# Relation-typed graph attention with edge softmax, output projection and layer norm

A Trainium2 kernel in Tile, and a series of changes to it. Each change is traced through the code, then its result is given.

`windowed_path` builds a key/value table and the first rows of a query table in DRAM, then walks 196 groups of 512 destination-sorted edges in one step loop under `tc.manual_schedule()`. Group g has its logits computed in step g, and its values weighted 16 to 19 steps later, in step `at_k[g]`, once the per-block maxima are known. Key and value rows wait in a ring of `kvs_` buffers filled by indirect DMAs on the GpSimd queue, while the `hold` pool keeps each group's one-hot matrix `hot` and logits `lg`. Groups 3, 6, 9, 12 and 15 (`XG`) get rows of x instead, from which TensorE computes their keys and values. Tile orders readers and writers as the code lists them, so which group a buffer holds depends on the place of each call in the loop; `general_path` serves inputs that fail the checks.

## The inputs

The reference program's inputs, by name, type and shape:

~~~text
x: float32 [3125, 128]
src: int32 [100000]
dst: int32 [100000]
edge_type_5: int32 [100000]
L0_gnn_W_Q: float32 [5, 8, 128, 16]
L0_gnn_W_K: float32 [5, 8, 128, 16]
L0_gnn_W_V: float32 [5, 8, 128, 16]
L0_gnn_attn_bias: float32 [5, 8]
L0_gnn_out_proj_w: float32 [128, 128]
L0_gnn_out_proj_b: float32 [128]
L0_gnn_ln_gamma: float32 [128]
L0_gnn_ln_beta: float32 [128]
~~~

## The kernel

This version passes the check below. Parts that the changes do not touch are left out, as marked.

~~~python
from contextlib import ExitStack
import concourse.bass as bass
import concourse.tile as tile
from concourse import mybir
from concourse._compat import with_exitstack
from concourse.masks import make_identity
F32 = mybir.dt.float32
BF16 = mybir.dt.bfloat16
I32 = mybir.dt.int32
AF = mybir.ActivationFunctionType
ALU = mybir.AluOpType
AX = mybir.AxisListType
PSUM = bass.MemoryType.PSUM
DRAM = bass.MemoryType.DRAM
P = 128
N = 3125
NT = 25
NP = NT * P
R = 5
HEADS = 8
HD = 16
H = 128
E = 100000
C = 782
EP = P * C
NROW = R * NP
QW = H + HEADS
KVW = 2 * H
SW = H + 2 * HEADS
J = 34
NG = C // J
LN_EPS = 1e-5
BIG = 1e30
NEG4 = -4e9
GE = 512
T = GE // P
NGR = -(-E // GE)
HG = 99
HR = NGR - HG
GP = NGR * GE
WN = 25
WR = WN * R
CATCH_UP = ()
RH = 3
D = 64
LW = HEADS + 1
PW = H + HEADS
FAR = 4000
AHEAD = 3
LAG = 8
LAG_H = 7
HALVED = 0
SR = 250
NSR = E // SR
SB = P * E // N // SR
SPAD = 5
XG = range(3, 16, 3)
QB = 3
KVB = 23
HELD = 21
KVA = 9
@with_exitstack
def gnn_kernel(
    ctx: ExitStack,
    tc: tile.TileContext,
    x: bass.AP,
    src: bass.AP,
    dst: bass.AP,
    edge_type: bass.AP,
    w_q: bass.AP,
    w_k: bass.AP,
    w_v: bass.AP,
    attn_bias: bass.AP,
    out_w: bass.AP,
    out_b: bass.AP,
    gamma: bass.AP,
    beta: bass.AP,
    out: bass.AP,
):
    nc = tc.nc
    flag = ctx.enter_context(tc.tile_pool(name="flag", bufs=1))
    n_bad_i = flag.tile([1, 1], I32, name="n_bad_i")
    with tc.manual_schedule():
        windowed_path(
            tc, n_bad_i, x, src, dst, edge_type, w_q, w_k, w_v, attn_bias, out_w, out_b,
            gamma, beta, out,
        )
    n_bad = nc.values_load(n_bad_i[0:1, 0:1], min_val=0, max_val=1 << 22)
    with tc.If(n_bad > 0):
        general_path(
            tc, x, src, dst, edge_type, w_q, w_k, w_v, attn_bias, out_w, out_b, gamma, beta, out
        )
def slack(n):
    n = min(n, N)
    e = E * n / N
    return int(5.0 * max(e * (1 - e / E), 0.0) ** 0.5) + 16 if 0 < n < N else 0
def full_at(n, more=0):
    last = E // N * n + slack(n) + more
    return -(-min(E, last) // GE) - 1 if n < N else NGR - 1
def block_of(g, ends=tuple(P * (b + 1) for b in range(NT))):
    return min(
        b for b, n in enumerate(ends)
        if n >= N or E // N * n - slack(n) >= min(E, (g + 1) * GE)
    )
NF = NT - 1 - HALVED
MB = [(P * b, P * (b + 1), None) for b in range(NF)]
for b in range(NF, NT):
    MB += [(n, min(n + P // 2, N), b) for n in range(P * b, min(P * (b + 1), N), P // 2)]
MEND = tuple(n for _, n, _ in MB)
NM = len(MB)
def windowed_path(
    tc, n_bad_i, x, src, dst, edge_type, w_q, w_k, w_v, attn_bias, out_w, out_b, gamma, beta, out
):
    nc = tc.nc
    ctx = ExitStack()
    const = ctx.enter_context(tc.tile_pool(name="const", bufs=1))
    dram = ctx.enter_context(tc.tile_pool(name="dram", bufs=1, space=DRAM))
    kv_d = dram.tile([((NT - 1) * P + 64) * R, KVW], F32, name="kv_d")
    q_d = dram.tile([NP * R, 3 * H], BF16, name="q_d")
    m_d = dram.tile([NP * R, 3 * HEADS], BF16, name="m_d")
    lg_d = dram.tile([GP, LW], F32, name="lg_d")
    key_d = dram.tile([NGR, GE], BF16, name="key_d")
    def keep(name, shape, dt=F32):
        return const.tile(shape, dt, name=name)
# ... lines 125 to 129 left out
    first5 = keep("first5", [1, NGR], I32)
    start_i = keep("start_i", [P, NM], I32)
    deg = keep("deg", [P, NM])
    bias_h = keep("bias_h", [P, R, HEADS // 2])
    oT = keep("oT", [P, N + WN])
# ... lines 135 to 140 left out
    wkv = keep("wkv", [P, R, 2, H])
    xi = keep("xi", [P, len(XG), T], I32)
    kvs_ = {}
    def buffers(those):
        for i in those:
            kvs_[i] = ctx.enter_context(tc.tile_pool(name=f"kvp{i}", bufs=1)).tile(
                [P, T, KVW], F32, name=f"kv{i}"
            )
    at_once = [*(g for g in range(5) if g not in XG), *XG]
    buffers(at_once)
    ahead = ctx.enter_context(tc.tile_pool(name="ahead", bufs=3))
    pre = ExitStack()
    load = pre.enter_context(tc.tile_pool(name="load", bufs=1))
    pps = pre.enter_context(tc.tile_pool(name="pps", bufs=1, space=PSUM))
    work = pre.enter_context(tc.tile_pool(name="work", bufs=2))
    full = (NT - 1) * P
    xn = load.tile([P, NT, H], F32, name="xn")
    nc.vector.memset(xn[:, NT - 1, :], 0.0)
    nc.sync.dma_start(xn[:, :4, :], x[: 4 * P].rearrange("(i p) h -> p i h", p=P))
    nc.sync.dma_start(
        xi,
        src[: (NGR - 1) * GE].rearrange("(g p t) -> p g t", p=P, t=T)[
            :, XG.start : XG.stop : XG.step, :
        ],
    )
    fr = load.tile([1, NGR + NSR], I32, name="fr")
# ... lines 167 to 177 left out
    wn = load.tile([3 * R * HEADS, H * HD], F32, name="wn")
# ... lines 179 to 187 left out
    lr = load.tile([1, NGR], I32, name="lr")
# ... lines 189 to 194 left out
    base = load.tile([HG, 2], I32, name="base")
    ident = keep("ident", [P, P])
    make_identity(nc, ident)
    def iota(name, pattern, n, base=0, mult=0, dt=F32, pool=const):
        t = pool.tile([P, n], dt, name=name)
        nc.gpsimd.iota(
            t, pattern=pattern, base=base, channel_multiplier=mult,
            allow_small_or_imprecise_dtypes=True,
        )
        return t
    node = iota("node", [[P, NT]], NT, mult=1)
    row_of = iota("row_of", [[0, 1]], 1, mult=1)
# ... lines 207 to 220 left out
    nextp = load.tile([P, P], F32, name="nextp")
    nc.vector.tensor_scalar(nextp, step, -1.0, None, op0=ALU.is_equal)
    wrap = load.tile([P, P], F32, name="wrap")
# ... lines 224 to 229 left out
    off = load.tile([1, NT], F32, name="off")
    cap = load.tile([P, NM], F32, name="cap")
# ... lines 232 to 235 left out
    off_h = load.tile([P, NT], F32, name="off_h")
    for b in range(NF, NT - 1):
        nc.gpsimd.memset(off_h[:, b : b + 1], float(slack(P * b + P // 2)))
    warm = load.tile([1, 1], F32, name="warm")
    nc.scalar.copy(warm, eps_t[0:1, :])
    for n in range(8):
        busy = pps.tile([P, 4, P], F32, name="busy", tag="pr", bufs=4)
# ... lines 243 to 247 left out
    for d0 in range(0, HD, 4):
        wp = pps.tile([P, 4, 3, R, HEADS], F32, name="wp", tag="wp", bufs=2)
# ... lines 250 to 257 left out
    def load_rows(name, a, pad):
        t = load.tile([HG, 2, GE], I32, name=name)
# ... lines 260 to 267 left out
        )
        return t
    dst_r = load_rows("dst_r", dst, FAR)
    typ_r = load_rows("typ_r", edge_type, 0)
    src_r = load_rows("src_r", src, 0)
    firsts = load.tile([P, (NT + 2) * SB], F32, name="firsts")
    nc.vector.memset(firsts[:, :SPAD], -1.0)
    nc.vector.memset(firsts[:, SPAD + NSR :], float(FAR))
    frf = load.tile([1, NGR + NSR], F32, name="frf")
    def begins():
        nc.vector.tensor_copy(frf, fr)
        fp = pps.tile([P, NSR], F32, name="fp", tag="tr", bufs=2)
        nc.tensor.matmul(fp, ones[0:1, :], frf[:, NGR:], start=True, stop=True)
        nc.vector.tensor_copy(firsts[:, SPAD : SPAD + NSR], fp)
    nodes = load.tile([1, NGR - 1], F32, name="nodes")
    def windows_a():
        nc.vector.tensor_copy(first, frf[:, :NGR])
        nc.vector.tensor_scalar_mul(first5, frf[:, :NGR], float(R))
        nc.vector.tensor_tensor(
            nodes, frf[:, 1:NGR], frf[:, : NGR - 1], op=ALU.subtract
        )
    def windows_b():
        fp = pps.tile([P, NGR - 1], F32, name="fp", tag="tr", bufs=2)
        nc.tensor.matmul(fp, ones[0:1, :], nodes, start=True, stop=True)
        shift = load.tile([P, NGR - 1], F32, name="shift")
        nc.vector.tensor_scalar(shift, fp, float(R), row_of, op0=ALU.mult, op1=ALU.subtract)
        nc.vector.tensor_tensor(
            carried[:, 1:, :], shift[:, :, None].to_broadcast([P, NGR - 1, R]),
            less_r[:, None, :].to_broadcast([P, NGR - 1, R]), op=ALU.is_equal,
        )
    grp = load.tile([P, NT], F32, name="grp")
    grp_i = load.tile([P, NT], I32, name="grp_i")
    nodeh = load.tile([P, NT], F32, name="nodeh")
    nc.vector.tensor_scalar_add(nodeh, node, -0.5)
    into = load.tile([P, NT], F32, name="into")
    live = {}
    def window(g, table, engine):
        return nc.values_load(
            table[0:1, g : g + 1],
            engines=[engine],
            min_val=0,
            max_val=(N - 1) * (R if table is first5 else 1),
            skip_runtime_bounds_check_because="destinations are nodes",
        )
    SPE, ACTE = mybir.EngineType.SP, mybir.EngineType.Activation
    def fetch_keys(g):
        kt = ahead.tile([P, T, P], BF16, name="kt")
        nc.sync.dma_start(kt.rearrange("w t p -> w (t p)"), key_d[g].partition_broadcast(P))
        live["kt", g] = kt
    def fetch_q(g):
        qw = ahead.tile([P, 3, H], BF16, name="qw")
        f = window(g, first5, SPE)
        nc.sync.dma_start(qw.rearrange("w s h -> w (s h)"), q_d[bass.ds(f, P), :])
        live["qw", g] = qw
    kept = {}
    def turn(b):
        tp = pps.tile([P, P], F32, name="tp", tag="tr", bufs=2)
        nc.tensor.transpose(tp, xn[:, b, :], ident)
        if b < QB:
            kept[b] = xT = load.tile([P, P], F32, name=f"xT{b}")
        else:
            xT = work.tile([P, P], F32, name="xT", bufs=4)
        nc.vector.tensor_copy(xT, tp)
        return xT
    def table(b, xT):
        n_ = P if b < NT - 1 else 64
        kvs = work.tile([P, R * 2, H], F32, name="kvs", bufs=3)
        wf = wkv.rearrange("h r s c -> h (r s) c")
        for n, (c0, c1) in enumerate(((0, 4), (4, 8), (8, 10))):
            pr = pps.tile([P, 4, H], F32, name="pr", tag="pr", bufs=4)
# ... lines 338 to 348 left out
    def rows_of():
        less = load.tile([P, NT, 3, SB], F32, name="less")
# ... lines 351 to 360 left out
    def in_row(b):
        dr = work.tile([P, SR], I32, name="dr", bufs=8)
        nc.gpsimd.indirect_dma_start(
            out=dr, out_offset=None, in_=dst.rearrange("(g i) -> g i", i=SR),
            in_offset=bass.IndirectOffsetOnAxis(ap=grp_i[:, b : b + 1], axis=0),
        )
        return dr
    def count(b, dr):
        sign = work.tile([P, SR], F32, name="sign")
        nc.scalar.activation(
            sign, dr, AF.Sign, bias=nodeh[:, b : b + 1], scale=-1.0,
            accum_out=into[:, b : b + 1],
        )
    kvrow = load.tile([HG, 2, GE], F32, name="kvrow")
    keyr = load.tile([HG, 2, GE], F32, name="keyr")
    typr = load.tile([HG, 2, GE], F32, name="typr")
    def keys_a():
        nc.vector.tensor_copy(base, dst_r[:, :, 0])
        basef = load.tile([HG, 2], F32, name="basef")
        nc.vector.tensor_copy(basef, base)
        for s in range(2):
            nc.vector.tensor_scalar(
                keyr[:, s, :], dst_r[:, s, :], basef[:, s : s + 1], float(R),
                op0=ALU.subtract, op1=ALU.mult,
            )
    def keys_b():
        nc.vector.tensor_tensor(keyr, keyr, typ_r, op=ALU.add)
        keyb = load.tile([HG, 2, T, P], BF16, name="keyb")
        nc.vector.tensor_copy(keyb, keyr.rearrange("g s (p t) -> g s t p", t=T))
        nc.scalar.dma_start(key_d[:HG, :], keyb[:, 0].rearrange("g t p -> g (t p)"))
        for p0, p1 in ((0, HR - 1), (HR - 1, HR)):
            nc.scalar.dma_start(
                key_d[HG + p0 : HG + p1, :], keyb[p0:p1, 1].rearrange("g t p -> g (t p)")
            )
    def keys_c():
        nc.vector.scalar_tensor_tensor(
            kvrow.rearrange("g s i -> g (s i)"), src_r.rearrange("g s i -> g (s i)"), float(R),
            typ_r.rearrange("g s i -> g (s i)"), op0=ALU.mult, op1=ALU.add,
        )
        nc.scalar.activation(typr, typ_r, AF.Identity, bias=1.0)
    def along(a, s, put):
        ep = pps.tile([P, T, HG], F32, name="ep", tag="wp", bufs=2)
        for t in range(T):
            nc.tensor.transpose(ep[:, t, :], a[:, s, t::T], ident[:HG, :HG])
        n = HR if s else HG
        put(ep[:, :, :n], slice(s * HG, s * HG + n))
    def put_idx(ep, g):
        nc.vector.tensor_copy(idx[:, :, g], ep)
    def put_key(ep, g):
        nc.scalar.mul(nkey[:, :, g], ep, -1.0)
    def put_typ(ep, g):
        nc.scalar.copy(typ1[:, :, g], ep)
    def sorted_rows():
        srt = load.tile([HG, 2, GE], BF16, name="srt")
        nc.vector.tensor_tensor(
            srt[:, :, : GE - 1], dst_r[:, :, : GE - 1], dst_r[:, :, 1:], op=ALU.is_gt
        )
        nc.vector.tensor_reduce(vio[:HG, 0:1], srt[:, :, : GE - 1], AX.XY, ALU.add)
    def sorted_ends():
        lrf = load.tile([1, 2, NGR], F32, name="lrf")
# ... lines 421 to 430 left out
    begin = load.tile([P, NT + 1], F32, name="begin")
    degs = load.tile([P, NT], F32, name="degs")
    def starts():
# ... lines 434 to 439 left out
        endp = pps.tile([P, NT], F32, name="endp", tag="tr", bufs=2)
# ... lines 441 to 444 left out
    def halves():
        hp = pps.tile([P, 2, 2, NT - NF], F32, name="hp", tag="tr", bufs=2)
        for h in range(2):
            twice = load.tile([P, 2, P // 2], F32, name=f"twice{h}")
# ... lines 449 to 451 left out
            for i, a in enumerate((begin[:, NF:NT], degs[:, NF:])):
# ... lines 453 to 455 left out
                )
        n = NM - NF
        for i, to in enumerate((start_i, deg)):
            for h in range(2):
# ... lines 460 to 468 left out
    def checks():
        many = load.tile([P, NT], F32, name="many")
# ... lines 471 to 473 left out
        dev = load.tile([1, 2, NT], F32, name="dev")
# ... lines 475 to 478 left out
        if NF < NT - 1:
            half = slice(P // 2, P // 2 + 1)
            devh = load.tile([P, 2, NT - 1 - NF], F32, name="devh")
# ... lines 482 to 490 left out
        dsum = load.tile([1, 1], F32, name="dsum")
        nc.vector.tensor_reduce(dsum, dev[:, 0, :], AX.X, ALU.add)
        nc.vector.tensor_tensor(vio[0:1, 2:3], vio[0:1, 2:3], dsum, op=ALU.add)
        vp = pps.tile([P, 4], F32, name="vp", tag="tr", bufs=2)
# ... lines 495 to 497 left out
    ow = load.tile([P, H], F32, name="ow")
    def small_loads():
        nc.scalar.dma_start(beta_t, beta.partition_broadcast(P))
        nc.scalar.dma_start(gamma_t, gamma.partition_broadcast(P))
        nc.scalar.dma_start(ow, out_w)
        nc.scalar.dma_start(bias4, attn_bias.partition_broadcast(P))
        nc.scalar.dma_start(lift, out_b.rearrange("(o h) -> o h", o=1))
    def small():
# ... lines 506 to 512 left out
        op_ = pps.tile([P, P], F32, name="op_", tag="tr", bufs=2)
        nc.tensor.transpose(op_, ow, ident)
        nc.scalar.copy(out_wT, op_)
    def first_queries(b):
        q3 = work.tile([P, R, 3, H], BF16, name="q3s", bufs=QB)
        parts = []
        for c0, c1 in ((0, 3), (3, R)):
            pr = pps.tile([P, 4, H], F32, name="pr", tag="pr", bufs=4)[:, : c1 - c0, :]
            nc.tensor.matmul(pr, kept[b], wq[:, c0:c1, :], start=True, stop=True)
            nc.scalar.copy(q3[:, c0:c1, 0, :], pr)
            rem = work.tile([P, 3, H], F32, name="rem", bufs=2)[:, : c1 - c0, :]
# ... lines 524 to 532 left out
    def no_maxima():
        nc.scalar.dma_start(
            m_d.rearrange("(p a) c -> p (a c)", p=P), oT.bitcast(BF16)[:, : NT * R * 3 * HEADS]
        )
    side = {
        0: [begins],
        1: [rows_of],
        2: [windows_a],
        3: [windows_b],
        4: [keys_a],
        5: [keys_c],
        6: [lambda: along(kvrow, 0, put_idx)],
        7: [lambda: along(kvrow, 1, put_idx)],
        8: [keys_b],
        9: [small_loads],
        10: [lambda: along(keyr, 0, put_key)],
        11: [lambda: along(keyr, 1, put_key)],
        12: [lambda: along(typr, 0, put_typ)],
        13: [lambda: along(typr, 1, put_typ)],
        14: [no_maxima],
        15: [sorted_rows],
        17: [sorted_ends],
    }
    for i, g in enumerate(XG):
        for t in range(T):
            nc.gpsimd.indirect_dma_start(
                out=kvs_[g][:, t, H:], out_offset=None, in_=x[:, :],
                in_offset=bass.IndirectOffsetOnAxis(ap=xi[:, i, t : t + 1], axis=0),
            )
    rows, counted = {}, 0
    xT = {b: turn(b) for b in range(2)}
    for b in range(NT):
        if b + 2 < NT:
            xT[b + 2] = turn(b + 2)
        table(b, xT.pop(b))
        for f in side.get(b, ()):
            f()
        while b >= 1 and len(rows) < NT and len(rows) - counted < 8:
            rows[len(rows)] = in_row(len(rows))
        if b >= 3:
            count(counted, rows[counted])
            counted += 1
    first_queries(0)
    for g in range(3):
        fetch_keys(g)
    for g in range(3):
        fetch_q(g)
    while counted < NT:
        count(counted, rows[counted])
        counted += 1
    for b in range(1, QB):
        first_queries(b)
    small()
    starts()
    halves()
    checks()
    pre.close()
    ps = ctx.enter_context(tc.tile_pool(name="ps", bufs=2, space=PSUM))
    buffers(i for i in range(KVB) if i not in at_once)
    hold = ctx.enter_context(tc.tile_pool(name="hold", bufs=HELD))
    flow = ctx.enter_context(tc.tile_pool(name="flow", bufs=2))
    late_flow = ctx.enter_context(tc.tile_pool(name="late_flow", bufs=2))
    def gather(g):
        if g in XG:
            return
        kv = kvs_[g % KVB]
        for t in range(T):
            nc.gpsimd.indirect_dma_start(
                out=kv[:, t, :], out_offset=None, in_=kv_d[:, :],
                in_offset=bass.IndirectOffsetOnAxis(ap=idx[:, t, g : g + 1], axis=0),
            )
    def fetch_x(name, b):
        n = min(P, N - b * P)
        xb = flow.tile([P, H], F32, name=name, bufs=2 if name == "xq" else 3)
        if n < P:
            nc.vector.memset(xb, 0.0)
        nc.sync.dma_start(xb[:n], x[b * P : b * P + n, :])
        live[name, b] = xb
    def turn_q(b):
        tp = ps.tile([P, P], F32, name="tp", tag="fin", bufs=1)
        nc.tensor.transpose(tp, live.pop(("xq", b)), ident)
        live["tp"] = tp
    def turned(b):
        live["xT", b] = xT = flow.tile([P, P], F32, name="xTq", bufs=1)
        nc.scalar.copy(xT, live.pop("tp"))
        live["q3", b] = flow.tile([P, R, 3, H], BF16, name="q3", bufs=1)
    def queries(b, c0, c1):
        pr = ps.tile([P, c1 - c0, H], F32, name="prq", tag="fin", bufs=1)
        nc.tensor.matmul(pr, live["xT", b], wq[:, c0:c1, :], start=True, stop=True)
        live["pr"] = pr, live["q3", b][:, c0:c1], c1 - c0
    def first_part():
        pr, q3, n = live["pr"]
        nc.scalar.copy(q3[:, :, 0, :], pr)
    def remainder():
        pr, q3, n = live.pop("pr")
        rem = flow.tile([P, 3, H], F32, name="rem", bufs=1)
        nc.vector.tensor_tensor(rem[:, :n], pr, q3[:, :, 0, :], op=ALU.subtract)
        live["rem"] = rem[:, :n], q3
    def second_part():
        rem, q3 = live["rem"]
        nc.scalar.copy(q3[:, :, 1, :], rem)
    def third_part():
        rem, q3 = live.pop("rem")
        nc.vector.tensor_tensor(q3[:, :, 2, :], rem, q3[:, :, 1, :], op=ALU.subtract)
    def store_q(b):
        live.pop(("xT", b))
        nc.sync.dma_start(
            q_d[b * P * R : (b + 1) * P * R, :].rearrange("(p r) c -> p (r c)", r=R),
            live.pop(("q3", b)).rearrange("p r s h -> p (r s h)"),
        )
    def fetch_types(g):
        tr = ahead.tile([P, GE], I32, name="tr", bufs=1)
        nc.sync.dma_start(tr, edge_type[g * GE : (g + 1) * GE].partition_broadcast(P))
        live["tr", g] = tr
    def turn_x(g):
        xe = kvs_[g % KVB][:, :, H:]
        tx = ps.tile([P, T, P], F32, name="tx", tag="me")
        for t in range(T):
            nc.tensor.transpose(tx[:, t, :], xe[:, t, :], ident)
        live["tx", g] = tx
    def by_relation(g):
        tr, tx = live.pop(("tr", g)), live.pop(("tx", g))
        xm = late_flow.tile([P, R, T, P], F32, name="xm", tag="wl", bufs=1)
        for r in range(R):
            nc.vector.scalar_tensor_tensor(
                xm[:, r], tr.rearrange("h (p t) -> h t p", t=T), float(r), tx,
                op0=ALU.is_equal, op1=ALU.mult,
            )
        live["xm", g] = xm
    def products(g, t0):
        xm = live["xm", g]
        pk = ps.tile([P, 2, KVW], F32, name="pk", tag="me")
# ... lines 665 to 673 left out
    def put_kv(g, t0):
        nc.scalar.copy(kvs_[g % KVB][:, t0 : t0 + 2, :], live.pop(("pk", g, t0)))
    def spot(g):
        hot = hold.tile([WR, T, P], BF16, name="hot")
        nc.vector.tensor_scalar(hot, live.pop(("kt", g))[:WR], row_of[:WR], None, op0=ALU.is_equal)
        live["hot", g] = hot
    def spread_q(g):
        hot, qw = live["hot", g], live.pop(("qw", g))
        qe = ps.tile([P, T, H], F32, name="qe")
        for t in range(T):
            for s in range(3):
                nc.tensor.matmul(
                    qe[:, t, :], hot[:, t, :], qw[:WR, s, :], start=(s == 0), stop=(s == 2)
                )
        live["qe", g] = qe
    def types(g):
        lg = hold.tile([P, T, LW], F32, name="lg")
        nc.scalar.copy(lg[:, :, HEADS], typ1[:, :, g])
        live["lg", g] = lg
    def logits(g):
        kv, lg = kvs_[g % KVB], live["lg", g]
        prod = flow.tile([P, T, H], F32, name="prod", bufs=1)
        nc.vector.tensor_tensor(prod, kv[:, :, :H], live.pop(("qe", g)), op=ALU.mult)
        nc.vector.tensor_reduce(
            lg[:, :, :HEADS], prod.rearrange("p t (k d) -> p t k d", d=HD), AX.X, ALU.add
        )
    def store_logits(g):
        nc.sync.dma_start(
            lg_d[g * GE : (g + 1) * GE, :].rearrange("(p t) c -> p (t c)", t=T),
            live["lg", g].rearrange("p t c -> p (t c)"),
        )
    def maxima_load(b):
        ell = late_flow.tile([P, D, LW], F32, name="ell", bufs=1)
        nc.gpsimd.indirect_dma_start(
            out=ell.rearrange("p s c -> p (s c)"), out_offset=None,
            in_=lg_d[: (full_at(MEND[b], D) + 1) * GE, :],
            in_offset=bass.IndirectOffsetOnAxis(ap=start_i[:, b : b + 1], axis=0),
        )
        live["ell", b] = ell
    def maxima(b, c0, c1):
        whole = MB[b][2] is None
        nh = HEADS if whole else HEADS // 2
        if c0 == 0:
            ell = live.pop(("ell", b))
            by_head = ps.tile([P, HEADS, D], F32, name="by_head", bufs=1)[:, :nh]
# ... lines 719 to 726 left out
            mine = late_flow.tile([P, D], F32, name="mine", bufs=1)
# ... lines 728 to 730 left out
            mx = late_flow.tile([P, R, HEADS], F32, name="mx", bufs=1)
# ... lines 732 to 735 left out
        shut = late_flow.tile([P, R, D], F32, name="shut", bufs=1)
# ... lines 737 to 740 left out
        wl = late_flow.tile([P, RH * HEADS, D], F32, name="wl", tag="wl", bufs=1)
# ... lines 742 to 749 left out
        if c1 < R:
            return
        live.pop(("max", b))
        bias = bias4 if whole else bias_h
        nc.vector.tensor_tensor(mx, mx, bias, op=ALU.add)
        nc.vector.scalar_tensor_tensor(mx, mx, NEG4, bias, op0=ALU.max, op1=ALU.subtract)
        m3 = late_flow.tile([P, R, 2, 3, HEADS // 2], BF16, name="m3")
# ... lines 757 to 764 left out
        live["m3", b] = m3
    def store_m(b):
        n0, n1, part = MB[b]
        m3 = live.pop(("m3", b))
        to = m_d[n0 * R : (n0 + (P if part is None else P // 2)) * R, :]
        if part is None:
            nc.sync.dma_start(
                to.rearrange("(p r) c -> p (r c)", r=R), m3.rearrange("p r h s k -> p (r h s k)")
            )
        else:
            to = to.rearrange("(p r) (h c) -> h p r c", r=R, h=2)
            for h in range(2):
                nc.sync.dma_start(
                    to[h],
                    m3[h * P // 2 : (h + 1) * P // 2, :, 0].rearrange("p r s k -> p r (s k)"),
                )
    def fetch_m(g):
        mw = late_flow.tile([P, 2, 3, HEADS // 2], BF16, name="mw", bufs=4)
        f = window(g, first5, SPE)
        nc.sync.dma_start(mw.rearrange("w h s k -> w (h s k)"), m_d[bass.ds(f, P), :])
        live["mw", g] = mw
    def spread_m(g, times):
        me = ps.tile([P, T, times, 2, HEADS // 2], F32, name="me", tag="me")
# ... lines 788 to 796 left out
    def less_max(g):
        mde = live["mde", g]
        nc.vector.tensor_tensor(mde, live.pop(("lg", g))[:, :, :HEADS], mde, op=ALU.subtract)
    def exps(g):
        mde = live["mde", g]
        nc.scalar.activation(mde, mde, AF.Exp, scale=0.25)
    def weigh(g):
        wv, kv = late_flow.tile([P, T, PW], F32, name="wv"), kvs_[g % KVB]
        live["wv", g] = wv
        nc.vector.tensor_tensor(
            wv[:, :, :H].rearrange("p t (k d) -> p t k d", d=HD),
            kv[:, :, H:].rearrange("p t (k d) -> p t k d", d=HD),
            live["mde", g][:, :, :, None].to_broadcast([P, T, HEADS, HD]),
            op=ALU.mult,
        )
    def weights(g):
        nc.scalar.copy(live["wv", g][:, :, H:], live.pop(("mde", g)))
    def places(g, on_dve):
        at = late_flow.tile([P, T, WR], F32, name="at", bufs=3)
# ... lines 816 to 827 left out
    def sums(g, done):
        both = ps.tile([P, PW + WN], F32, name="pp")
# ... lines 830 to 844 left out
    def carry(g):
        if g < NGR - 1:
            pt = late_flow.tile([WR, PW], F32, name="pt")
            nc.scalar.copy(pt, live["pp", g])
            live["pt", g] = pt
    def norm(g):
        pp = live.pop(("pp", g))
        den = late_flow.tile([WR, HEADS], F32, name="den", bufs=1)
        nc.vector.tensor_scalar_add(den, pp[:, H:], 1e-12)
        nc.vector.reciprocal(den, den)
        o5 = late_flow.tile([WR, H], F32, name="o5")
# ... lines 856 to 862 left out
    def by_node(g):
        f = window(g, first, ACTE)
        nc.scalar.copy(oT[:, bass.ds(f, WN)], live.pop(("op", g)))
    def project(b):
        n = min(P, N - b * P)
        pj = ps.tile([P, H], F32, name="pj", tag="fin", bufs=1)
        nc.tensor.matmul(pj[:n], oT[:, b * P : b * P + n], out_wT, start=True, stop=False)
        nc.tensor.matmul(pj[:n], ones[0:1, :n], lift, start=False, stop=True)
        live["pj", b] = pj
    def pair():
        return late_flow.tile([P, 2, nc.vector.BN_AGGR_DIM], F32, name="mv", bufs=4)
    def moments(mv, h, n):
        stats = late_flow.tile([P, nc.vector.BN_STATS_DIM], F32, name="stats")
        nc.vector.bn_stats(stats[:n], h)
        nc.vector.bn_aggr(mv[:n], stats[:n])
    def residual(b):
# ... lines 879 to 884 left out
        h = late_flow.tile([P, H], F32, name="h", bufs=3)
# ... lines 886 to 888 left out
    def roots(b):
        sd = late_flow.tile([P, 2], F32, name="sd")
        nc.scalar.activation(sd, live["mv", b][:, :, 1], AF.Sqrt, bias=eps_t, scale=1.0)
        live["sd", b] = sd
    def norms(b):
        sd, mv = live.pop(("sd", b)), live.pop(("mv", b))
        nc.vector.reciprocal(sd, sd)
        if b < NT:
# ... lines 897 to 901 left out
            y = late_flow.tile([P, H], F32, name="y")
# ... lines 903 to 911 left out
        if b:
            n = min(P, N - (b - 1) * P)
            z = late_flow.tile([P, H], F32, name="z")
# ... lines 915 to 917 left out
            )
            live["z", b - 1] = z
    def store_z(b):
        n = min(P, N - b * P)
        nc.sync.dma_start(out[b * P : b * P + n, :], live.pop(("z", b))[:n, :])
    step_of, n = {}, 0
    for g in range(NGR):
        step_of[g] = n
        n += 2 if g in CATCH_UP else 1
    group_at = {k: g for g, k in step_of.items()}
    final = step_of[NGR - 1]
    def lag(b):
        return LAG if MB[b][2] is None else LAG_H
    full_step = [step_of[full_at(n, D)] for n in MEND]
    ready = [full_step[b] + lag(b) for b in range(NM)]
    at_k, k = {}, 0
    for v in range(NGR):
        k = max(k + 1, ready[block_of(v, MEND)])
        at_k[v] = k
    v_at = {k: v for v, k in at_k.items()}
    last_k = at_k[NGR - 1]
    done_at = {b: at_k[full_at(P * (b + 1))] + 4 for b in range(NT)}
    for b in range(1, NT):
        done_at[b] = max(done_at[b], done_at[b - 1] + 1)
    root_at = {b: d + 2 for b, d in done_at.items()}
    for b in range(NT):
        if final - 1 <= root_at[b] <= last_k:
            root_at[b] = max(last_k, root_at[b - 1]) + 1
    root_at[NT] = root_at[NT - 1] + 2
    norm_at = {b: r + (r < final - 1) for b, r in root_at.items()}
    x_at = {g: step_of[g] - 5 for g in XG}
    assert min(x_at.values()) >= -2 and max(x_at.values()) + 2 < at_k[0] - 1
    q_from = []
    for b in range(NT):
        f = step_of[min(g for g in range(NGR) if min(block_of(g) + 1, NT - 1) >= b)] - 10
        while any(f <= d <= f + 2 for d in done_at.values()):
            f -= 1
        q_from.append(f)
    gathered = 0
    for gathered in range(KVA):
        gather(gathered)
    assert all(q_from[b] >= 2 for b in range(QB, NT))
    for k in range(-4, root_at[NT] + 2):
        v, g = v_at.get(k), group_at.get(k)
        q_step = {k - f: b for b, f in enumerate(q_from) if b >= QB and -2 <= k - f <= 5}
        if k >= 0 and k + 3 in group_at:
            fetch_keys(group_at[k + 3])
            fetch_q(group_at[k + 3])
        if -2 in q_step:
            fetch_x("xq", q_step[-2])
        for b in range(NT):
            if done_at[b] - 1 == k:
                fetch_x("xr", b)
            if norm_at[b + 1] + 1 == k:
                store_z(b)
        for b in range(NM):
            if ready[b] - 3 == k:
                store_m(b)
        if 5 in q_step:
            store_q(q_step[5])
        for u in range(NGR):
            if max(at_k[u] - 3, ready[block_of(u, MEND)] - 2) == k:
                fetch_m(u)
        for u in XG:
            if x_at[u] - 2 == k:
                fetch_types(u)
        while gathered < NGR - 1 and step_of[gathered + 1] <= k + (AHEAD if k < final - 16 else 1):
            gathered += 1
            gather(gathered)
        for b in range(NM):
            if full_step[b] + 1 == k:
                maxima_load(b)
        for u in XG:
            if x_at[u] + 2 == k:
                put_kv(u, 0)
                put_kv(u, 2)
        for b in range(NT):
            if done_at[b] + 1 == k:
                residual(b)
        if v_at.get(k - 4) is not None:
            by_node(v_at[k - 4])
        if v_at.get(k - 2) is not None:
            carry(v_at[k - 2])
        if 1 in q_step:
            turned(q_step[1])
        if 3 in q_step or 4 in q_step:
            second_part()
        if 2 in q_step or 3 in q_step:
            first_part()
        if v_at.get(k + 1) is not None:
            spread_m(v_at[k + 1], 8 if k + 1 in group_at else 12)
        if v_at.get(k - 1) is not None or v_at.get(k - 3) is not None:
            sums(v_at.get(k - 1), v_at.get(k - 3))
        if k + 1 in group_at:
            spread_q(group_at[k + 1])
        if v is not None:
            weigh(v)
        if v_at.get(k + 1) is not None:
            less_max(v_at[k + 1])
            exps(v_at[k + 1])
        if v is not None:
            weights(v)
        if k + 1 in group_at:
            types(group_at[k + 1])
        if v_at.get(k - 2) is not None:
            norm(v_at[k - 2])
        if g is not None:
            logits(g)
            store_logits(g)
        if k + 2 in group_at:
            spot(group_at[k + 2])
        if v_at.get(k + 1) is not None:
            places(v_at[k + 1], 2 if k >= final - 1 else 0)
        if 3 in q_step or 4 in q_step:
            third_part()
        if 2 in q_step or 3 in q_step:
            remainder()
        for b in range(NM):
            whole = MB[b][2] is None
            if ready[b] - 5 == k and whole:
                maxima(b, 0, RH)
            if ready[b] - 4 == k:
                maxima(b, RH if whole else 0, R)
        for b in range(NT):
            if done_at[b] == k:
                project(b)
        for b in range(NT + 1):
            if root_at[b] == k:
                roots(b)
            if norm_at[b] == k:
                norms(b)
        for u in XG:
            if x_at[u] == k:
                turn_x(u)
# ... lines 1052 to 1059 left out
        if 2 in q_step:
            queries(q_step[2], RH, R)
    ctx.close()
@with_exitstack
def general_path(
    ctx: ExitStack,
    tc: tile.TileContext,
    x: bass.AP,
# ... lines 1068 to 1079 left out
):
    nc = tc.nc
    const = ctx.enter_context(tc.tile_pool(name="const", bufs=1))
    dram = ctx.enter_context(tc.tile_pool(name="dram", bufs=1, space=DRAM))
    ps = ctx.enter_context(tc.tile_pool(name="ps", bufs=1, space=PSUM))
    q_tab = dram.tile([NROW + 1, QW], F32, name="q_tab")
    kv_tab = dram.tile([NROW + 1, KVW], F32, name="kv_tab")
    presorted = dram.tile([EP, 2], I32, name="presorted")
    by_pair = dram.tile([EP, 2], I32, name="by_pair")
    states = dram.tile([EP + 1, SW], F32, name="states")
    edges = ctx.enter_context(tc.tile_pool(name="edges", bufs=1))
    pay = edges.tile([P, C, 2], I32, name="pay")
    pos = edges.tile([P, C], F32, name="pos")
    pos_i = edges.tile([P, C], I32, name="pos_i")
    ones_c = edges.tile([P, C], F32, name="ones_c")
    nc.vector.memset(ones_c, 1.0)
    load_ctx = ExitStack()
    load = load_ctx.enter_context(tc.tile_pool(name="load", bufs=1))
    def load_edges(name, a, pad):
        t = load.tile([P, C], I32, name=name)
        nc.vector.memset(t, pad)
        for p0, p1 in ((0, 112), (112, 127)):
            rows = a[p0 * C : p1 * C]
            nc.sync.dma_start(t[p0:p1, :], rows.rearrange("(p c) -> p c", c=C))
        rest = E - 127 * C
        nc.sync.dma_start(t[127:128, :rest], a[127 * C : E].rearrange("(p c) -> p c", p=1))
        return t
    dst_t = load_edges("dst_t", dst, 0)
    typ_t = load_edges("typ_t", edge_type, R)
    src_t = load_edges("src_t", src, 0)
    x_t = const.tile([P, NT, H], F32, name="x_t")
# ... lines 1111 to 1114 left out
    ident = const.tile([P, P], F32, name="ident")
    make_identity(nc, ident)
    step_i = const.tile([P, P], I32, name="step_i")
    nc.gpsimd.iota(step_i, pattern=[[1, P]], base=0, channel_multiplier=-1)
    lane = const.tile([P, P], BF16, name="lane")
# ... lines 1120 to 1122 left out
    row0 = const.tile([P, 1], F32, name="row0")
# ... lines 1124 to 1130 left out
    before = const.tile([P, P], F32, name="before")
    nc.vector.tensor_scalar(before, step_i, 0.0, None, op0=ALU.is_gt)
    upto = const.tile([P, P], F32, name="upto")
    nc.vector.tensor_scalar(upto, step_i, 0.0, None, op0=ALU.is_ge)
    ones = const.tile([P, P], F32, name="ones")
    nc.vector.memset(ones, 1.0)
    zeros = const.tile([1, KVW], F32, name="zeros")
# ... lines 1138 to 1147 left out
    def scatter(table, group):
        for j in range(C):
            st = nc.gpsimd.indirect_dma_start(
                out=table[:, :],
                out_offset=bass.IndirectOffsetOnAxis(ap=pos_i[:, j : j + 1], axis=0),
                in_=pay[:, j, :],
                in_offset=None,
            )
            tc.declare_no_dep(st.ins, group=group, reason="every edge has a row of its own")
            tc.add_to_no_dep_group(group, st.ins)
    digit = load.tile([P, C], I32, name="digit")
    here = load.tile([P, C], F32, name="here")
    run = load.tile([P, C], F32, name="run")
    off = load.tile([P, 1], F32, name="off")
    so_far = load.tile([P, 1], F32, name="so_far")
    value = load.tile([P, 1], F32, name="value")
    def rank_by_digit(n_values):
# ... lines 1165 to 1167 left out
        with tc.For_i(0, n_values, 1):
            nc.vector.tensor_scalar(here, digit, value, None, op0=ALU.is_equal)
            nc.vector.tensor_tensor_scan(run, ones_c, here, 0.0, op0=ALU.mult, op1=ALU.add)
            both = ps.tile([P, 2], F32, name="small", tag="small", bufs=2)
# ... lines 1172 to 1187 left out
    gamma_t = const.tile([P, H], F32, name="gamma_t")
    nc.sync.dma_start(gamma_t, gamma.partition_broadcast(P))
    beta_t = const.tile([P, H], F32, name="beta_t")
    nc.sync.dma_start(beta_t, beta.partition_broadcast(P))
    out_b_t = const.tile([P, H], F32, name="out_b_t")
    nc.sync.dma_start(out_b_t, out_b.partition_broadcast(P))
    eps_t = const.tile([P, 1], F32, name="eps_t")
    nc.vector.memset(eps_t, LN_EPS)
    def transposed(in_, name):
        t = ps.tile([P, P], F32, name=name, tag="tr", bufs=2)
        nc.tensor.transpose(t, in_, ident)
        return t
    out_wT = const.tile([P, H], F32, name="out_wT")
    with tc.tile_pool(name="proj", bufs=2) as proj:
        w = proj.tile([P, 3 * R, H], F32, name="w", bufs=1)
# ... lines 1203 to 1208 left out
        bias4 = proj.tile([P, R, HEADS], F32, name="bias4", bufs=1)
        nc.scalar.dma_start(bias4, attn_bias.partition_broadcast(P))
        nc.vector.tensor_scalar_mul(bias4, bias4, 4.0)
        ow = proj.tile([P, H], F32, name="ow", bufs=1)
# ... lines 1213 to 1216 left out
        for i in range(NT):
            xT = proj.tile([P, P], F32, name="xT")
            nc.vector.tensor_copy(xT, transposed(x_t[:, i, :], "xT_ps"))
            qs = proj.tile([P, R, QW], F32, name="qs")
            kvs = proj.tile([P, R, 2, H], F32, name="kvs")
            kvf = kvs.rearrange("p r s h -> p (r s) h")
            for n, (b0, b1) in enumerate(((0, 4), (4, 7), (7, 11), (11, 15))):
                pr = ps.tile([P, 4, H], F32, name="pr", bufs=3)
# ... lines 1225 to 1237 left out
    last_i = const.tile([P, P], I32, name="last_i")
    with tc.tile_pool(name="hist", bufs=2) as hist:
        digit_i = hist.tile([P, 2, C], I32, name="digit_i", bufs=1)
        nc.vector.tensor_scalar(digit_i[:, 0, :], pay[:, :, 1], P - 1, None, op0=ALU.bitwise_and)
        nc.vector.tensor_scalar(digit_i[:, 1, :], pay[:, :, 1], 7, None, op0=ALU.arith_shift_right)
        digits = hist.tile([P, 2, C], BF16, name="digits", bufs=1)
        nc.vector.tensor_copy(digits, digit_i)
        table = ps.tile([P, P], F32, name="table", tag="acc")
        for g in range(NG):
            hot = hist.tile([P, 2, J, P], BF16, name="hot")
# ... lines 1248 to 1262 left out
        n_edges = hist.tile([P, P], F32, name="n_edges", bufs=1)
        nc.vector.tensor_copy(n_edges, table)
        ends = ps.tile([P, 2, P], F32, name="ends", tag="acc")
        nc.tensor.matmul(ends[:, 0, :], upto, n_edges, start=True, stop=True)
        nc.tensor.matmul(ends[:, 1, :], ones, n_edges, start=True, stop=True)
        first = hist.tile([P, P + 1], F32, name="first", bufs=1)
# ... lines 1269 to 1273 left out
        last = hist.tile([P, P], F32, name="last", bufs=1)
# ... lines 1275 to 1277 left out
    idx = edges.tile([P, C, 2], I32, name="idx")
    nc.sync.dma_start(idx, by_pair.rearrange("(p c) w -> p c w", c=C))
    reset = edges.tile([P, C], F32, name="reset")
# ... lines 1281 to 1283 left out
    trail = const.tile([P, SW], F32, name="trail")
    state_rows = states[:EP].rearrange("(p c) w -> p c w", c=C)
    with tc.tile_pool(name="flow", bufs=2) as flow:
        old = None
        for g in range(NG):
            j0 = g * J
            q = flow.tile([P, J, QW], F32, name="q")
            kv = flow.tile([P, J, KVW], F32, name="kv")
# ... lines 1292 to 1301 left out
            st = flow.tile([P, J, SW], F32, name="st")
# ... lines 1303 to 1306 left out
            lg = flow.tile([P, J, HEADS], F32, name="lg")
# ... lines 1308 to 1321 left out
            ex = flow.tile([P, 2, J, HEADS], F32, name="ex")
# ... lines 1323 to 1359 left out
    with tc.tile_pool(name="carry", bufs=1) as carry:
        key0 = carry.tile([P, 1], F32, name="key0")
        nc.vector.tensor_copy(key0, idx[:, 0, 1:2])
        key1 = carry.tile([P, 1], F32, name="key1")
        nc.vector.tensor_copy(key1, idx[:, C - 1, 1:2])
        same = carry.tile([P, P], F32, name="same")
# ... lines 1366 to 1373 left out
        shut = carry.tile([P, P], F32, name="shut")
# ... lines 1375 to 1378 left out
        wide = carry.tile([P, HEADS, P], F32, name="wide")
# ... lines 1380 to 1382 left out
        cm = carry.tile([P, HEADS], F32, name="cm")
        nc.vector.tensor_reduce(cm, wide, AX.X, ALU.max)
        part = carry.tile([P, HEADS, P], F32, name="part")
# ... lines 1386 to 1394 left out
        came = ps.tile([P, H + HEADS], F32, name="came", tag="acc")
# ... lines 1396 to 1400 left out
        lead = carry.tile([P, C], F32, name="lead")
        nc.vector.tensor_scalar(lead, idx[:, :, 1], key0, None, op0=ALU.is_equal)
        end = carry.tile([P, 1], F32, name="end")
        nc.vector.tensor_reduce(end, lead, AX.X, ALU.add)
        end_i = carry.tile([P, 1], I32, name="end_i")
        nc.vector.tensor_tensor(end_i, end, row0, op=ALU.add)
        got = carry.tile([P, SW], F32, name="got")
# ... lines 1408 to 1413 left out
        new = carry.tile([P, SW], F32, name="new")
        nm = new[:, H + HEADS :]
        nc.vector.tensor_tensor(nm, got[:, H + HEADS :], cm, op=ALU.max)
        f = carry.tile([P, 2, HEADS], F32, name="f")
# ... lines 1418 to 1420 left out
        add = carry.tile([P, H + HEADS], F32, name="add")
# ... lines 1422 to 1438 left out
    with tc.tile_pool(name="node", bufs=3) as node:
        def normed(y, h):
            stats = node.tile([P, nc.vector.BN_STATS_DIM], F32, name="stats")
            nc.vector.bn_stats(stats, h)
            mv = node.tile([P, nc.vector.BN_AGGR_DIM], F32, name="mv")
            nc.vector.bn_aggr(mv, stats)
            sd = node.tile([P, 1], F32, name="sd")
            nc.scalar.activation(sd, mv[:, 1:2], AF.Sqrt, bias=eps_t, scale=1.0)
            nc.vector.reciprocal(sd, sd)
            nc.vector.tensor_scalar(y, h, mv[:, 0:1], sd, op0=ALU.subtract, op1=ALU.mult)
        for i in range(NT):
            sg = node.tile([P, R, SW], F32, name="sg")
# ... lines 1451 to 1458 left out
            den = node.tile([P, R, HEADS], F32, name="den")
            nc.vector.tensor_scalar_add(den, sg[:, :, H : H + HEADS], 1e-12)
            nc.vector.reciprocal(den, den)
            o5 = node.tile([P, R, HEADS, HD], F32, name="o5")
# ... lines 1463 to 1469 left out
            o = node.tile([P, H], F32, name="o")
            nc.vector.tensor_reduce(o, o5.rearrange("p r k d -> p (k d) r"), AX.X, ALU.add)
            oT = node.tile([P, P], F32, name="oT")
            nc.scalar.copy(oT, transposed(o, "o_ps"))
            pj = ps.tile([P, H], F32, name="pj", tag="pr", bufs=3)
            nc.tensor.matmul(pj, oT, out_wT, start=True, stop=True)
            h = node.tile([P, H], F32, name="h")
            nc.vector.tensor_tensor(h, pj, out_b_t, op=ALU.add)
            nc.vector.tensor_tensor(h, h, x_t[:, i, :], op=ALU.add)
            y = node.tile([P, H], F32, name="y")
# ... lines 1480 to 1483 left out
            z = node.tile([P, H], F32, name="z")
# ... lines 1485 to 1487 left out
_INS = [
# ... lines 1489 to 1501 left out
def kernel(**inputs):
# ... lines 1503 to 1507 left out
    for name in _INS:
        a = np.ascontiguousarray(inputs[name])
        arrays[f"in_{name}"] = a
        args.append(
            nc.dram_tensor(f"in_{name}", a.shape, mybir.dt.from_np(a.dtype), kind="ExternalInput").ap()
        )
    args.append(nc.dram_tensor("out_0", (N, H), F32, kind="ExternalOutput").ap())
    with tile.TileContext(nc) as tc:
        gnn_kernel(tc, *args)
    r = run_bass_kernel_spmd(nc, [arrays], core_ids=[0])
    return r.results[0]["out_0"]
~~~

## The check

Each version is built for the chip and then run in the instruction-level simulator with its race detector on. The run must end, and the outputs must be finite and agree with the reference within bounds. A version can fail by a data race (a PSUM bank conflict among them), a semaphore race, a deadlock, NaN or inf, wrong values, a read of memory that it has not written, or a refusal by the build. The simulator fills memory that was never written with NaN and refuses most reads of bytes that still belong to an earlier tile. Tile gives a tile its slot at its first write; tiles of one tag take their slots in the order in which the code first writes them, while other ready work may be reordered; a deadlock over slots is found when the kernel is built.

## Change 1, to the kernel above

This one passes the check and is taken as given; some later changes start from it.

~~~diff
--- before.py
+++ after.py
@@ -46,7 +46,7 @@
 LW = HEADS + 1
 PW = H + HEADS
 FAR = 4000
-AHEAD = 3
+AHEAD = 2
 LAG = 8
 LAG_H = 7
 HALVED = 0
@@ -56,8 +56,7 @@
 SPAD = 5
 XG = range(3, 16, 3)
 QB = 3
-KVB = 23
-HELD = 21
+KVB = 24
 KVA = 9
 @with_exitstack
 def gnn_kernel(
@@ -589,7 +588,7 @@
     pre.close()
     ps = ctx.enter_context(tc.tile_pool(name="ps", bufs=2, space=PSUM))
     buffers(i for i in range(KVB) if i not in at_once)
-    hold = ctx.enter_context(tc.tile_pool(name="hold", bufs=HELD))
+    hold = ctx.enter_context(tc.tile_pool(name="hold", bufs=KVB - AHEAD))
     flow = ctx.enter_context(tc.tile_pool(name="flow", bufs=2))
     late_flow = ctx.enter_context(tc.tile_pool(name="late_flow", bufs=2))
     def gather(g):
~~~

## Change 2, on top of change 1

~~~diff
--- before.py
+++ after.py
@@ -46,7 +46,7 @@
 LW = HEADS + 1
 PW = H + HEADS
 FAR = 4000
-AHEAD = 2
+AHEAD = 3
 LAG = 8
 LAG_H = 7
 HALVED = 0
~~~

AHEAD goes from 2 to 3, so gathers are issued a step earlier for most of the loop and hold has 21 slots per tag instead of 22. Two things are to be checked: whether the last readers of hot and lg free a hold slot before spot and types need it, and whether gather(g) follows weigh of group g - KVB in kvs_[g % KVB].

`types(g)` first writes `lg` in step g - 1, and `less_max(g)`, its last reader, pops it in step `at_k[g]` - 1. `spot(g)` first writes `hot` in step g - 2. `spread_q` reads it in step g - 1 without popping it, and `spread_m(g)` carries the window rows `mw` onto the same edges in step `at_k[g]` - 1. The constants make `at_k[g]` - g equal to 16 for groups 0 to 6, 18 for 7 to 21 and 19 from 22 on. With 21 slots, a writer for g takes the slot of g - 21, whose late readers stand in step g - 3 or earlier. That is ahead of both `spot(g)` and `types(g)`, so neither waits on later work.

`gather(g)` stands before the loop for groups 0 to 8, in step g - 3 up to group 181, and in step g - 1 after that, where the bound is k + 1. With `KVB` 24 its buffer held group g - 24, which `weigh` reads in step g - 5 or earlier. The gather follows that read and still precedes `logits(g)` in step g. SBUF use falls by one `hold` slot per tag.

Verdict: it passes the check.

Result: the version passed the check.

## Change 3, on top of change 2

~~~diff
--- before.py
+++ after.py
@@ -56,7 +56,7 @@
 SPAD = 5
 XG = range(3, 16, 3)
 QB = 3
-KVB = 24
+KVB = 22
 KVA = 9
 @with_exitstack
 def gnn_kernel(
~~~

KVB goes from 24 to 22, which shortens the ring of kvs_ buffers by two and, through KVB - AHEAD, gives hold 19 slots per tag. Two things are to be checked: whether gather(g) comes after weigh of group g - 22 has read kvs_[g % KVB], and whether hot and lg each find a hold slot whose earlier readers can all run first.

For groups 9 to 181 `gather(g)` stands in step g - 3, and `at_k[g]` - g is 19 from group 22 on. So `gather(44)` and `weigh(22)`, both on `kvs_[0]`, share step 41, and the while loop comes before `weigh(v)`. `weigh(22)` would take group 44's values. That fault needs a run to show, and the build comes first.

For `hold`, `types(g)` reuses the `lg` slot of g - 19, read by `less_max` earlier in the same step or before it. `hot` is written a step sooner: `spot(48)` in step 46 needs the slot of group 29, while slots hold groups 29 to 47. `spread_q` leaves `live["hot", g]` in place for `spread_m(29)`, in step `at_k[29]` - 1 = 47.

`q_from[8]` is 44, so step 46 has 2 in `q_step`. On VectorE, `remainder()` queues behind the stalled `spot(48)`. On TensorE, `queries(q_step[2], RH, R)` needs the single `fin` slot, held by the earlier `prq` until `remainder()` reads it. `spread_m(29)` follows that matmul on TensorE. `hot` waits for `spread_m`, that for `queries`, that for `remainder`, that for `spot`: the circle is closed.

Verdict: it deadlocks.

Result: the version deadlocked.

~~~text
DeadlockException: Deadlock detected!
Tile prq_4865 (needed by I-4866, InstMatmult from kernel.py::620) is waiting for a slot of tag 'fin' of pool 'ps' (bufs=1); all of that tag's slots are held by prq_4777.
Tile hot_4855 (needed by I-4856, InstTensorScalarPtr from kernel.py::677) is waiting for a slot of tag 'hot' (without tag= or offset=, a tile's tag is its name) of pool 'hold' (bufs=19); all of that tag's slots are held by hot_3070, hot_3158, hot_3262, hot_3364, hot_3471, hot_3560, hot_3651, hot_3751, hot_3838, hot_3930, hot_4029, hot_4131, hot_4221, hot_4301, hot_4385, hot_4483, hot_4569, hot_4652, hot_4756.
If the tiles on a line above must be live at the same time, raise bufs= for their tag or give some of them another tag.
  line 1514, in kernel: with tile.TileContext(nc) as tc:
~~~

## Change 4, to the kernel above

~~~diff
--- before.py
+++ after.py
@@ -56,7 +56,7 @@
 SPAD = 5
 XG = range(3, 16, 3)
 QB = 3
-KVB = 23
+KVB = 22
 HELD = 21
 KVA = 9
 @with_exitstack
~~~

KVB goes from 23 to 22, so the ring of kvs_ buffers has one fewer, while AHEAD and HELD keep their values. Two things are to be checked: whether the x rows and put_kv results of the XG groups stay in kvs_ until their last reads, and whether each gather(g) is issued after weigh has read group g - 22 from kvs_[g % KVB].

The x rows of an `XG` group go into `kvs_[g][:, t, H:]`, `turn_x` reads them in step g - 5, and `put_kv` writes keys and values in step g - 3. `weigh` reads groups 3, 6, 9, 12 and 15 in steps 19, 22, 27, 30 and 33. The next writer, `gather(g + 22)`, stands in steps 22, 25, 28, 31 and 34. Each comes after the read, so these groups keep their data.

For group 22, `block_of` tests 12288 - 535 = 11753 against 23 * 512 = 11776, so it falls in block 3. `full_step[3]` is 33 and `LAG` is 8, so `at_k[22]` is 41. `gather(44)` is issued once 44 <= k + 3, which is also step 41, and 44 % 22 = 22 % 22 = 0.

Within a step the while loop with `gather` stands before `weigh(v)`. Tile takes that as write, then read: `weigh(22)` multiplies group 22's exponentials by group 44's value rows. The distance stays 19, so groups 22 to 159 all suffer this. The rows are valid numbers, so the sums are finite, but they belong to other edges.

Verdict: it gives wrong values.

Result: the version gave wrong values.

~~~text
output 0 (3125, 128): relative error 4.989e-01 (under 2e-2 is asked for); farthest at (522, 94): -1.5789108276367188 for 2.3151967525482178
~~~

## Change 5, to the kernel above

~~~diff
--- before.py
+++ after.py
@@ -46,7 +46,7 @@
 LW = HEADS + 1
 PW = H + HEADS
 FAR = 4000
-AHEAD = 3
+AHEAD = 2
 LAG = 8
 LAG_H = 7
 HALVED = 0
~~~

AHEAD goes from 3 to 2, so before the last steps each gather in the loop is issued two steps ahead of its group instead of three; KVB and HELD stay. Two things are to be checked: whether gather(g) still precedes logits(g) and weigh(g) in the code for every group, and whether it follows weigh of group g - KVB, which used the same kvs_ buffer.

`CATCH_UP` is empty, so `step_of[g]` is g. Groups 0 to 8 are handled by `for gathered in range(KVA)` before the loop. The while loop then reaches groups 9 to 180 in step g - 2, and groups from 181 on in step g - 1, where the bound becomes k + 1. `logits(g)` runs in step g and `weigh(g)` in step `at_k[g]`, 16 to 19 steps later. For the `XG` groups `gather` returns and `put_kv` fills the buffer in step `x_at[g]` + 2 = g - 3. Every buffer is therefore written before both reads in the code, and Tile makes the reads wait for the DMAs.

With `KVB` 23 the earlier holder of `kvs_[g % KVB]` is group g - 23. `at_k[u]` - u is at most 19, so its `weigh` stands in step g - 4 or earlier, at least two steps before `gather(g)`. The gather's write waits only for work already behind it in the code. Each `kvs_` tile is allocated once and `hold` keeps 21 slots, so the later gather adds no wait for a slot.

Verdict: it passes the check.

Result: the version passed the check.

## Change 6, on top of change 1

~~~diff
--- before.py
+++ after.py
@@ -592,8 +592,6 @@
     flow = ctx.enter_context(tc.tile_pool(name="flow", bufs=2))
     late_flow = ctx.enter_context(tc.tile_pool(name="late_flow", bufs=2))
     def gather(g):
-        if g in XG:
-            return
         kv = kvs_[g % KVB]
         for t in range(T):
             nc.gpsimd.indirect_dma_start(
~~~

The early return in gather for groups in XG is removed, so those groups also get indirect DMAs from kv_d into kvs_[g % KVB]. Two things are to be checked: whether logits and weigh of an XG group read that group's own key and value rows from kvs_, and whether columns H: of kvs_[g % KVB] hold the rows of x when turn_x(g) transposes them.

`gather(g)` now fills all of `kvs_[g]` for groups 3, 6, 9, 12 and 15, and `put_kv` writes the same buffer in step `x_at[g]` + 2 = g - 3. With `AHEAD` 2, groups 9, 12 and 15 are gathered in step g - 2, after `put_kv`, so `logits` and `weigh` find the table's own key and value rows. Groups 3 and 6 are gathered by `for gathered in range(KVA)` before the loop, so their last writer is `put_kv`, in steps 0 and 3.

Columns `H:` of `kvs_[3]` and `kvs_[6]` first receive rows of x from the indirect DMAs of the preamble. The new `gather(3)` and `gather(6)` replace them with value rows from `kv_d` before the loop begins. `turn_x` transposes those columns in steps -2 and 1, and `by_relation` masks the result into `xm`, the input of `products`. Value rows are thus projected as if they were x, and `put_kv` lays the outcome over both halves of the buffer.

Logits and weighted values of edges 1536 to 2047 and 3072 to 3583 come from these rows. They are finite, but the destinations around nodes 48 to 63 and 96 to 111 get wrong attention.

Verdict: it gives wrong values.

Result: the version gave wrong values.

~~~text
output 0 (3125, 128): relative error 6.804e-02 (under 2e-2 is asked for); farthest at (103, 43): -0.822733461856842 for 2.8202011585235596
~~~
